# A change to a kernel

A Trainium2 kernel in raw Bass. Each change is traced through the code before it is run; then its result is given, and at the end why.

## The inputs

The reference program's inputs, by name, type and shape:

~~~text
x: float32 [6250, 128]
src: int32 [100000]
dst: int32 [100000]
edge_attr_32: float32 [100000, 32]
edge_weight: float32 [100000]
L0_gnn_W1: float32 [128, 128]
L0_gnn_b1: float32 [128]
L0_gnn_W2: float32 [128, 1]
L0_gnn_b2: float32 [1]
L0_gnn_W4: float32 [128, 128]
L0_gnn_b4: float32 [128]
L1_gnn_W0: float32 [128, 128]
L1_gnn_b0: float32 [128]
L1_gnn_W1: float32 [128, 128]
L1_gnn_b1: float32 [128]
L1_gnn_attention: float32 [2, 4, 32]
L1_gnn_scale: float32 [2, 4, 32]
L1_gnn_offset: float32 [2, 4, 32]
L2_gnn_Wq: float32 [128, 128]
L2_gnn_bq: float32 [128]
L2_gnn_Wk: float32 [128, 128]
L2_gnn_bk: float32 [128]
L2_gnn_Wv: float32 [128, 128]
L2_gnn_bv: float32 [128]
L2_gnn_We: float32 [32, 8]
L2_gnn_be: float32 [8]
L2_gnn_Wo: float32 [128, 128]
L2_gnn_bo: float32 [128]
L2_gnn_ln1_g: float32 [128]
L2_gnn_ln1_b: float32 [128]
L2_gnn_W1: float32 [128, 512]
L2_gnn_b1: float32 [512]
L2_gnn_W2: float32 [512, 128]
L2_gnn_b2: float32 [128]
L2_gnn_ln2_g: float32 [128]
L2_gnn_ln2_b: float32 [128]
L3_gnn_W1: float32 [128, 128]
L3_gnn_a_src1: float32 [4, 32]
L3_gnn_a_dst1: float32 [4, 32]
L3_gnn_b1: float32 [128]
L3_gnn_W2: float32 [128, 128]
L3_gnn_a_src2: float32 [4, 32]
L3_gnn_a_dst2: float32 [4, 32]
L3_gnn_b2: float32 [128]
~~~

## The kernel

This version passes the check below. Parts that the changes do not touch are left out, as marked.

~~~python
import concourse.bass as bass
from concourse import mybir
from contextlib import ExitStack
F32 = mybir.dt.float32
I32 = mybir.dt.int32
BF16 = mybir.dt.bfloat16
ALU = mybir.AluOpType
ACT = mybir.ActivationFunctionType
AX = mybir.AxisListType
N = 6250
E = 100000
D = 128
P = 128
CH = 784
EP = P * CH
B = 14
NG = CH // B
IT = NG // 2
NB = 49
NP = NB * P
KB = 7
KG = NB // KB
LASTV = E - (P - 1) * CH
ROWS = N - (NB - 1) * P
BIG = 1e30
BQ = EP // P
HEADS = [1, 4, 8, 4, 4]
HD1 = [129, 33, 17, 33, 33]
FW = [h * d for h, d in zip(HEADS, HD1)]
GW = [257, 136, 264, 136, 136]
VO = [128, 0, 128, 0, 0]
SW = [129, 136, 144, 136, 136]
ZW = [128, 0, 128, 4, 4]
GMAX, SMAX = max(GW), max(SW)
BIAS = ["L0_gnn_b1", "L0_gnn_W2", "L0_gnn_b4", "L1_gnn_b0", "L1_gnn_b1", "att", "scale0", "scale1",
        "offset0", "offset1", "L2_gnn_bq", "L2_gnn_bk", "L2_gnn_bv", "L2_gnn_bo", "L2_gnn_ln1_g",
        "L2_gnn_ln1_b", "L2_gnn_b2", "L2_gnn_ln2_g", "L2_gnn_ln2_b", "L3_gnn_b1", "L3_gnn_b2",
        "L3_gnn_a_src1", "L3_gnn_a_dst1", "L3_gnn_a_src2", "L3_gnn_a_dst2"]
class Steps:
    def __init__(self, sem, start=0):
        self.sem, self.base, self.k, self.it, self.per = sem, start, 0, None, 0
    def loop(self, it, per):
        self.it, self.per, self.k = it, per, 0
    def close(self, turns):
        assert self.k == self.per, (str(self.sem), self.k, self.per)
        self.base += turns * self.per
        self.it, self.k = None, 0
    def add(self, by=1):
        if self.it is None:
            self.base += by
        else:
            self.k += by
    def value(self):
        return self.base if self.it is None else self.it * self.per + (self.base + self.k)
def build(nc, a, out):
    with ExitStack() as ctx:
        def sb(name, shape, dt=F32):
            return ctx.enter_context(nc.sbuf_tensor(name, shape, dt))
        def sem(name):
            return ctx.enter_context(nc.semaphore(name))
        def dram(name, shape, dt=F32):
            return nc.dram_tensor(name, shape, dt, kind="Internal").ap()
# ... lines 63 to 76 left out
        rows = sb("rows", [P, 2 * B * GMAX])
        dstf = sb("dstf", [P, 2, B, D])
        sums = sb("sums", [P, 2 * B * SMAX])
        msg = sb("msg", [P, B * max(FW)])
        ebuf = sb("ebuf", [P, 8 * CH])
        X = sb("X", [P, NB, D])
# ... lines 83 to 93 left out
        bias = sb("bias", [P, len(BIAS), D])
# ... lines 95 to 98 left out
        WA = [sb(f"WA{p}", [P, 256 if p < 3 else 136]) for p in range(5)]
# ... lines 100 to 111 left out
        cg = sb("cg", [P, 2, B])
# ... lines 113 to 116 left out
        df = sb("df", [P, 8 * (B + 1)])
        ex = sb("ex", [P, 8 * (B + 1)])
        wt = sb("wt", [P, 2, B])
# ... lines 120 to 125 left out
        fixr = sb("fixr", [P, SMAX])
# ... lines 127 to 173 left out
        LB = CH // 7
        lowT = aflat[0:LB, o + 2 * CH:o + 2 * CH + 7 * P].rearrange("r (b c) -> r b c", b=7)
        ntile = B * P
        def hot(at, w):
            half = B * w // 2
            return rows[:, at:at + half].bitcast(BF16).rearrange("p (b w) -> p b w", b=B)
        def hot_turned(at, w):
            half = B * w // 2
            return rows[:, at:at + half].bitcast(BF16).rearrange("p (w b) -> p w b", b=B)
        hotL = [hot_turned(s * ntile // 2, P) for s in range(2)]
        same = [hot(ntile + s * ntile // 2, P) for s in range(2)]
        hotH = [hot_turned(2 * ntile + s * (B * NB // 2), NB) for s in range(2)]
        hotT = [sums[:, s * ntile:(s + 1) * ntile].rearrange("p (b w) -> p b w", b=B) for s in range(2)]
        cell = msg[:, 0:(B + 1) * NB].rearrange("p (b w) -> p b w", w=NB)
        picked = msg[:, (B + 1) * NB:(2 * B + 1) * NB].rearrange("p (b w) -> p b w", w=NB)
        sorted3 = rows[:, 0:CH * 3].rearrange("p (c k) -> p c k", k=3)
        chunkf = ebuf[:, 7 * CH + 4 * P:7 * CH + 4 * P + 8]
        psT = ctx.enter_context(nc.psum_tensor("psT", [P, 1024], F32))
        psM = ctx.enter_context(nc.psum_tensor("psM", [P, 4, 512], F32))
        psX = ctx.enter_context(nc.psum_tensor("psX", [P, 1024], F32))
        psMf = psM[:, :, :].rearrange("p a b -> p (a b)")
        mm256 = psMf[:, 0:KB * 256].rearrange("p (b d) -> p b d", d=256)
        mmX = psX[:, 0:KB * D].rearrange("p (b d) -> p b d", d=D)
        loaded = sem("loaded")
        attr_ready = sem("attr_ready")
        zeroed = sem("zeroed")
        slim_zeroed = sem("slim_zeroed")
        zero_tile = sem("zero_tile")
        pool_const = sem("pool_const")
        consts = sem("consts")
        dst_saved = sem("dst_saved")
        sampled = sem("sampled")
        samples_in = sem("samples_in")
# ... lines 207 to 240 left out
        msg_ready = sem("msg_ready")
        hold_step = sem("hold_step")
        acc_step = sem("acc_step")
# ... lines 244 to 263 left out
        dst_used = sem("dst_used")
        attr_landed = [sem(f"attr_landed{s}") for s in range(2)]
        attr_turned = sem("attr_turned")
        attr_copied = sem("attr_copied")
        ebias_done = sem("ebias_done")
        ebias_kept = sem("ebias_kept")
        scores_ready = sem("scores_ready")
        weights_ready = sem("weights_ready")
# ... lines 272 to 308 left out
        outp = sem("outp")
        def bb(name):
            return BIAS.index(name)
        def grp(it):
            return bass.ds(it * KB, KB)
        LOADS = 8 + len(BIAS) + 3 + 12 + 4
        block = ctx.enter_context(nc.Block())
        XS = [1, 1, 1, 3, 1, 0]
        ZW6 = ZW + [0]
        NAC = [0, 2, 2, 3, 1, 2]
        KD = [3, 23, 19, 32, 14, 16]
        MSG_PARTS = [1, 5, 9, 13]
        KE = [8, 18, 20, 18, 18]
        @block.sync
        def _(sp):
            n = [0]
            def load(dst_ap, src_ap):
                sp.dma_start(dst_ap, src_ap).then_inc(loaded, 16)
                n[0] += 1
            for q, by in ((search_used, 1), (nrow_used, 1), (group_over, 1), (n_stage, 1), (tab_saved, 16), (dtab_saved, 16),
                          (rows_used, 2), (sums_saved[0], 16), (sums_saved[1], 16),
                          (dst_used, 1), (attr_turned, 2), (attr_copied, 1), (ebias_done, 1), (ebias_kept, 1),
                          (hist_used, 2), (built, 2), (place_used, 2)):
                sp.sem_inc(q, by)
            sp.wait_ge(zero_tile, 5)
            load(dsti[0:P - 1, :], a["dst"][0:(P - 1) * CH].rearrange("(p c) -> p c", c=CH))
            load(dsti[P - 1:P, 0:LASTV], a["dst"][(P - 1) * CH:E].rearrange("(p c) -> p c", p=1))
            load(X[:, 0:NB - 1, :], a["x"][0:(NB - 1) * P, :].rearrange("(b p) d -> p b d", p=P))
            load(X[0:ROWS, NB - 1, :], a["x"][(NB - 1) * P:N, :])
            load(src[0:P - 1, 0:CH], a["src"][0:(P - 1) * CH].rearrange("(p c) -> p c", c=CH))
            load(src[P - 1:P, 0:LASTV], a["src"][(P - 1) * CH:E].rearrange("(p c) -> p c", p=1))
            load(ew[0:P - 1, :], a["edge_weight"][0:(P - 1) * CH].rearrange("(p c) -> p c", c=CH))
            load(ew[P - 1:P, 0:LASTV], a["edge_weight"][(P - 1) * CH:E].rearrange("(p c) -> p c", p=1))
            for k, name in enumerate(BIAS):
# ... lines 343 to 392 left out
            for s in range(2):
                sp.wait_ge(sort_out[s], 16 * B * IT)
            sp.dma_start(rows[:, 0:CH * 3], by_src.rearrange("(p c) k -> p (c k)", c=CH)).then_inc(sorted_in, 16)
            sp.wait_ge(ends1_copied, 1)
            sp.dma_start(ends_src.rearrange("(b p) o -> b (p o)", p=P), endT).then_inc(ends1_saved, 16)
            tab = Steps(n_stage, 1)
            for ph in range(6):
                if ph < 5:
                    with sp.Fori(0, KG) as it:
# ... lines 402 to 404 left out
                        sp.dma_start(table[ph].rearrange("(b p) w -> p b w", p=P)[:, grp(it), :],
                                     stage[:, 0:KB * GW[ph]].rearrange("p (b w) -> p b w", b=KB)).then_inc(tab_saved, 16)
                        if ZW[ph]:
                            sp.dma_start(dst_table[ph].rearrange("(b p) w -> p b w", p=P)[:, grp(it), :],
                                         zst[:, 0:KB * ZW[ph]].rearrange("p (b w) -> p b w", b=KB)).then_inc(dtab_saved, 16)
                    tab.close(KG)
                else:
# ... lines 412 to 425 left out
                if ZW[ph]:
# ... lines 427 to 429 left out
                    sp.wait_ge(scattered, 16 * NB * done)
                    sp.dma_start(view[:, 0, :], zrow[:, 0:ZW[ph]]).then_inc(zfirst_out, 16)
                    sp.wait_ge(zfirst_out, 16 * done)
                    if ZW[ph] == 4:
                        sp.wait_ge(tab_saved, 16 + 16 * KG * (ph + 1))
                        sp.wait_ge(dtab_saved, 16 + 16 * KG * done)
                        sp.dma_start(rows[:, 0:CH * 4], view.rearrange("p c d -> p (c d)")).then_inc(slim_in, 16)
                if ZW[ph] == D:
                    q = 1 + [0, 2].index(ph) * NG
                    with sp.Fori(0, IT) as it:
                        for s in range(2):
                            g = it * 2 + s
                            sp.wait_ge(dst_used, g + q)
                            sp.dma_start(dstf[:, s, :, :].rearrange("p b d -> p (b d)"),
                                         view[:, bass.ds(g * B, B), :].rearrange("p b d -> p (b d)")).then_inc(dst_landed[s], 16)
                if ph == 1:
                    sp.wait_ge(attr_ready, 32)
                    with sp.Fori(0, IT) as it:
                        for s in range(2):
                            g = it * 2 + s
                            sp.wait_ge(attr_turned, g + 1)
                            at = bass.ds(g * (B * 32), B * 32)
                            sp.dma_start(attr[0:P - 1, s, :], a["edge_attr_32"][0:(P - 1) * CH, :].rearrange("(p c) d -> p (c d)", c=CH)[:, at]).then_inc(attr_landed[s], 16)
                            sp.dma_start(attr[P - 1:P, s, :], attr_tail.rearrange("(p c) d -> p (c d)", p=1)[:, at]).then_inc(attr_landed[s], 16)
        @block.gpsimd
        def _(pool):
# ... lines 456 to 479 left out
            def scatter_turn(it, first=False):
                for s in range(2):
                    g = it * 2 + s
                    pool.wait_ge(place_ready, g + 1)
                    pool.sem_inc(pool_turn, 1)
                    for j in range(B):
                        pool.indirect_dma_start(by_src[:, :], bass.IndirectOffsetOnAxis(ap=place[:, s, j:j + 1], axis=0),
                                                payload[:, s, j, :], None).then_inc(sort_out[s], 16)
                    if s or not first:
                        pool.wait_ge(sort_out[1 - s], (it + s) * (16 * B))
                        pool.sem_inc(place_used, 1)
# ... lines 491 to 507 left out
            def gather_sums(p):
                nix.add()
                pool.wait_ge(last_staged, nix.value())
                pool.sem_inc(pool_turn, 1)
                pool.wait_ge(nrow_used, used.value())
                pool.sem_inc(pool_turn, 1)
                for b in range(KB):
                    pool.indirect_dma_start(nrow[:, b * SW[p]:(b + 1) * SW[p]], None, states[p][:, :],
                                            bass.IndirectOffsetOnAxis(ap=last_idx[:, b:b + 1], axis=0)).then_inc(nrow_in, 16)
                used.add()
# ... lines 518 to 591 left out
        def _(pe):
            def turn(blocks, src_of):
                for b in range(blocks):
                    last = pe.transpose(psT[:, b * P:(b + 1) * P], src_of(b), ident[:, :])
                return last
# ... lines 597 to 621 left out
            def prefixes(s):
                for i in range(B):
                    for k in range(2):
                        lo = max(i, 7 * k)
                        if lo < 7 * k + 7:
                            m = pe.matmul(psM[:, k, (lo - 7 * k) * NB:7 * NB].rearrange("p (c w) -> p c w", w=NB), hotL[s][:, :, i],
                                          hotH[s][:, :, i].unsqueeze(1).to_broadcast([P, 7 * k + 7 - lo, NB]),
                                          start=(i == 0), stop=(i == 7 * k + 6))
                m.then_inc(prefix_done, 1)
            def rank_turn(it, last=False):
                for s in range(2):
                    g = it * 2 + s
                    pe.wait_ge(cell_ready, g + 1)
                    for j in range(B):
                        t = psX[:, j // 7 * 512 + j % 7 * NB:j // 7 * 512 + (j % 7 + 1) * NB]
                        pe.matmul(t, hotT[s][:, j, :], cell[:, j, :], start=True, stop=False)
                        m = pe.matmul(t, same[s][:, j, :], hotH[s][:, :, j], start=False, stop=True)
                    m.then_inc(ranks_done, 1)
                    if not (last and s):
                        pe.wait_ge(built, g + 4)
                        prefixes(1 - s)
# ... lines 643 to 662 left out
            for ph in range(5):
# ... lines 664 to 714 left out
                if ph == 1:
                    with pe.Fori(0, IT) as it:
                        for s in range(2):
# ... lines 718 to 720 left out
                            for q in range(4):
                                w = P if q < 3 else 64
                                m = pe.transpose(psT[0:w, q * P:(q + 1) * P], attr[:, s, q * P:q * P + w], ident[:, :])
                            m.then_inc(attr_turned, 1)
                            pe.wait_ge(attr_copied, g + 2)
                            pe.wait_ge(ebias_kept, g + 1)
                            for q in range(4):
                                w = P if q < 3 else 64
                                m = pe.matmul(psX[:, q * 32:q * 32 + w // 4], attrT[0:w, q * P:(q + 1) * P], Web[0:w, 0:w // 4],
                                              start=True, stop=True)
                            m.then_inc(ebias_done, 1)
                H, F, d1 = HEADS[ph], FW[ph], HD1[ph]
                last = sums[:, (B + B - 1) * SW[ph]:2 * B * SW[ph]]
                pe.wait_ge(sums_ready, NG * (ph + 1))
                if ph == 0:
                    pe.matmul(psX[:, 0:F], chains[0][:, :], last[:, 0:F], start=True, stop=True).then_inc(st_carry, 1)
                    continue
                pe.wait_ge(st_diag, ph)
# ... lines 739 to 751 left out
        def _(act):
            step = Steps(act_step)
            act.wait_ge(lowT_done, 1)
            act.activation(lowT[:, 0:4, :].rearrange("r b c -> r (b c)"), psT[0:LB, 0:512], ACT.Copy)
            act.activation(lowT[:, 4:7, :].rearrange("r b c -> r (b c)"), psT[0:LB, 512:7 * P], ACT.Copy).then_inc(lowT_copied, 1)
            used = Steps(search_used, 1)
            act.wait_ge(coarse_done, 1)
            with act.Fori(0, KG) as it:
                used.loop(it, 1)
                act.wait_ge(search_used, used.value())
                act.sem_inc(act_step, 1)
                act.activation(last_idx[:, :], crsi[:, grp(it)], ACT.Copy).then_inc(search_idx, 1)
                used.add()
            used.close(KG)
            act.wait_ge(endsT_ready, 1)
            act.activation(endT, psT[0:NB, 0:P], ACT.Copy).then_inc(ends_copied, 1)
            act.wait_ge(index_ready, 1)
            act.wait_ge(ends1_T, 1)
            act.activation(endT, psT[0:NB, 0:P], ACT.Copy).then_inc(ends1_copied, 1)
            act.wait_ge(order_ready, 1)
            t = Steps(n_t)
            aq = Steps(n_act)
            ff = Steps(n_ff)
            for ph in range(6):
                def turned():
                    t.add()
                    act.wait_ge(n_t, t.value())
                    act.activation(xT[:, 0:512], psT[:, 0:512], ACT.Copy)
                    act.activation(xT[:, 512:KB * P], psT[:, 512:KB * P], ACT.Copy).then_inc(n_xT, 1)
                def call(o_ap, i_ap, f, **kw):
                    aq.add()
                    act.wait_ge(n_act, aq.value())
                    act.activation(o_ap, i_ap, f, **kw).then_inc(n_actd, 1)
                def root(k, n, e):
                    call(small[:, k, 0:n], small[:, k, 0:n], ACT.Sqrt, scale=n / (KB * D), bias=eps[:, e:e + 1])
                def sums_index(g):
                    act.activation(last_idx[:, :], nidx[:, 2 if ph == 2 else 0, grp(g)], ACT.Copy).then_inc(last_staged, 1)
                def features(g):
                    if ph:
# ... lines 791 to 798 left out
                    if ph == 3:
# ... lines 800 to 802 left out
                        for half in range(2):
                            for c in range(2):
                                for q in range(2):
                                    ff.add()
                                    act.wait_ge(n_ff, ff.value())
                                    act.activation(hT[:, half * 2 + c, q * 448:(q + 1) * 448], psM[:, c * 2 + q, 0:448], ACT.Gelu,
                                                   scale=1.0, bias=b1c[:, half * 2 + c:half * 2 + c + 1]).then_inc(n_gelu, 1)
                        root(1, KB, 0)
                        root(1, KB, 0)
# ... lines 812 to 818 left out
                    if ph in (1, 2, 3):
                        act.activation(X[:, grp(g), :], t1[:, :, 0:D], ACT.Copy).then_inc(n_kept, 1)
                def tables(g, ahead=False):
                    if ph == 1:
                        root(1, 28, 1)
                    if ph in (0, 2, 4) or ph == 3 and ahead:
                        act.wait_ge(group_over, g + (1 + KG * [0, 2, 3, 4].index(ph)))
                        act.sem_inc(act_step, 1)
                        act.activation(first_idx[:, :], nidx[:, 1, grp(g)], ACT.Copy).then_inc(first_staged, 1)
                if ph:
                    sums_index(0)
# ... lines 830 to 843 left out
                H, d1, F, W = HEADS[ph], HD1[ph], FW[ph], SW[ph]
                act.wait_ge(rows_used, 2 + ph * NG)
                source = src1 if ph == 1 else src
                for s in range(2):
                    act.activation(idx[:, s, :], source[:, s * B:(s + 1) * B], ACT.Copy).then_inc(idx_staged, 1)
                with act.Fori(0, IT) as it:
                    for s in range(2):
                        g = it * 2 + s
                        if ph == 1:
                            act.wait_ge(attr_turned, g + 3)
                            act.sem_inc(act_step, 1)
                            act.activation(attrT[:, 0:3 * P], psT[:, 0:3 * P], ACT.Copy)
                            act.activation(attrT[0:64, 3 * P:4 * P], psT[0:64, 3 * P:4 * P], ACT.Copy).then_inc(attr_copied, 1)
                        act.wait_ge(scores_ready, g + (1 + ph * NG))
                        if ph == 0:
                            act.activation(ex[:, s * B:(s + 1) * B], ex[:, s * B:(s + 1) * B], ACT.Exp, scale=-1.0, bias=b2b[:, 0:1]).then_inc(gate_ready, 1)
                            act.wait_ge(weights_ready, g + 1)
                            act.sem_inc(act_step, 1)
                            for j in range(B):
                                at = (s * B + j) * GW[0] + D
                                m = act.activation(msg[:, j * F:(j + 1) * F], rows[:, at:at + F], ACT.Copy, scale=wt[:, s, j:j + 1])
                                if j in MSG_PARTS[:-1]:
                                    m.then_inc(msg_ready, 1)
                            m.then_inc(rows_used, 1)
                        else:
                            n = H * (B + 1)
                            act.activation(ex[:, 0:n], df[:, 0:n], ACT.Exp).then_inc(weights_ready, 1)
                        act.wait_ge(rows_used, g + (3 + ph * NG))
                        act.sem_inc(act_step, 1)
                        act.activation(idx[:, s, :], source[:, bass.ds((g + 2) * B, B)], ACT.Copy).then_inc(idx_staged, 1)
                        act.wait_ge(sums_ready, g + (1 + ph * NG))
                        act.dma_start(states[ph][0:EP, :].rearrange("(p c) w -> p c w", c=CH)[:, bass.ds(g * B, B), :].rearrange("p b w -> p (b w)"),
                                      sums[:, s * B * W:(s + 1) * B * W]).then_inc(sums_saved[s], 16)
                if ph == 0:
                    continue
                act.wait_ge(st_diff, ph)
                act.activation(dflat[:, 1024:1024 + H * P], dflat[:, 1024:1024 + H * P], ACT.Exp).then_inc(st_exp, 1)
                act.wait_ge(st_turn, ph)
                for k in range(H // 4):
                    m = act.activation(dflat[:, 2048 + k * 512:2048 + (k + 1) * 512], psM[:, 2 + k, :], ACT.Copy)
                m.then_inc(st_copy, 1)
                act.wait_ge(fix_pair, ph)
                act.activation(fixm[:, 2:4, 0:H], fixm[:, 0:2, 0:H], ACT.Exp).then_inc(fix_exp, 1)
        @block.vector
        def _(dve):
            st = Steps(dve_step)
            def link(ins):
                ins.then_inc(dve_step, 1)
                st.add()
                dve.wait_ge(dve_step, st.value())
            def note(ins):
                ins.then_inc(dve_step, 1)
                st.add()
            def tell(ins, steps):
                ins.then_inc(steps.sem, 1)
                steps.add()
                dve.wait_ge(steps.sem, steps.value())
            def tt(o_, a_, b_, op):
                return dve.tensor_tensor(o_, a_, b_, op)
            def ts(o_, a_, s1, op0, s2=None, op1=None):
                if op1 is None:
                    return dve.tensor_scalar(o_, a_, s1, None, op0)
                return dve.tensor_scalar(o_, a_, s1, s2, op0, op1)
            def cp(o_, a_):
                return dve.tensor_scalar(o_, a_, 1.0, None, ALU.mult)
            def stt(o_, a_, s_, b_, op0, op1):
                return dve.scalar_tensor_tensor(o_, a_, s_, b_, op0, op1)
            def red(o_, a_, op=ALU.add):
                return dve.tensor_reduce(o_, a_, AX.X, op)
# ... lines 913 to 930 left out
            link(ts(tA, ident[:, :], dstF[:, 0:1], ALU.mult))
            dve.tensor_scalar(tB, ident[:, :], dstF[:, CH - 1:CH], None, ALU.mult).then_inc(diag_ready, 1)
            link(dve.tensor_copy(chunkf[:, 0:1], fixi[:, 0:1]))
            link(dve.tensor_copy(fixi[:, 0:1], dstF[:, 0:1]))
            dve.tensor_scalar(fixi[:, 1:2], dstF[:, 0:1], 1.0, None, ALU.add).then_inc(first_ready, 1)
            link(dve.memset(cont[:, 0:1], 0.0))
            link(tt(cont[:, 1:CH], dstF[:, 1:CH], dstF[:, 0:CH - 1], ALU.is_equal))
            link(dve.tensor_copy(colf[:, :], coli))
            def chain_masks(k, first, last):
                link(stt(chains[k][:, :], psX[:, 0:P], last, tmpm, ALU.is_equal, ALU.mult))
                link(stt(fars[k][:, :], psX[:, P:2 * P], first, tmp2, ALU.is_equal, ALU.mult))
                link(ts(fars[k][:, :], fars[k][:, :], -1.0, ALU.add, BIG, ALU.mult))
# ... lines 943 to 964 left out
            GS = NG // KG
            use = Steps(search_used, 1)
            with dve.Fori(0, KG) as it:
                use.loop(it, 1)
                st.loop(it, KB - 1)
                for k in range(GS):
# ... lines 971 to 973 left out
                    tt(hotL[s], lowb[:, ce].unsqueeze(1).to_broadcast([P, P, B]), numbers, ALU.is_equal)
                    tt(hotH[s], highb[:, ce].unsqueeze(1).to_broadcast([P, NB, B]), numbers[:, 0:NB, :], ALU.is_equal).then_inc(hist_ready, 1)
                dve.wait_ge(search_rows, it * (16 * KB) + 16 * KB)
                for b in range(KB):
# ... lines 978 to 985 left out
            dve.wait_ge(hist_done, 1)
            dve.tensor_copy(cnt, psM[:, 0, 0:NB]).then_inc(base_asked, 1)
            dve.wait_ge(base_asked, 1)
            dve.wait_ge(base_sums, 1)
            link(dve.tensor_tensor_scan(incl, ones[:, 0:NB], psX[:, 64:64 + NB], 0.0, ALU.mult, ALU.add))
            link(tt(incl, incl, psX[:, 64:64 + NB], ALU.subtract))
            dve.tensor_tensor(base, incl, psX[:, 0:NB], ALU.add).then_inc(base_ready, 1)
            dve.wait_ge(base_ready, 1)
            def build(g, it1, s):
                ce = bass.ds(g * B, B)
                link(cp(lowg[:, :], lowf[:, ce]))
                tt(hotL[s], lowb[:, ce].unsqueeze(1).to_broadcast([P, P, B]), numbers, ALU.is_equal)
                tt(hotH[s], highb[:, ce].unsqueeze(1).to_broadcast([P, NB, B]), numbers[:, 0:NB, :], ALU.is_equal)
                dve.wait_ge(low_landed[s], it1 * 16 + 16)
                ts(hotT[s], dstf[:, s, :, :], nodef[:, 0:1], ALU.is_equal)
                for j in range(B):
                    m = stt(same[s][:, j, :], dstf[:, s, j, :], lowg[:, j:j + 1], tmpm, ALU.is_equal, ALU.mult)
                m.then_inc(built, 1)
                dve.wait_ge(built, g + 3)
            def place_turn(it, last=False):
                for s in range(2):
# ... lines 1007 to 1025 left out
                    link(red(spot[:, :], picked))
                    cp(place[:, s, :], spot[:, :]).then_inc(place_ready, 1)
                    dve.wait_ge(place_ready, g + 1)
            dve.wait_ge(hist_used, 2 * IT + 2)
# ... lines 1030 to 1050 left out
            link(tt(chunkf[:, 1:2], fixr[:, 0:1], chunkf[:, 0:1], ALU.min))
            dve.tensor_scalar(fixi[:, 1:2], chunkf[:, 1:2], -1.0, None, ALU.add).then_inc(index_ready, 1)
            dve.wait_ge(index_ready, 1)
            dve.wait_ge(sorted_in, 16)
# ... lines 1055 to 1064 left out
            link(ts(tA, ident[:, :], cslast[:, 0:1], ALU.mult))
            dve.tensor_scalar(tB, ident[:, :], cslast[:, 1:2], None, ALU.mult).then_inc(diag1_ready, 1)
            dve.tensor_tensor(endf, base, cnt, ALU.add).then_inc(ends1_ready, 1)
            dve.wait_ge(ends1_ready, 1)
# ... lines 1069 to 1074 left out
            link(tt(chunkf[:, 1:2], fixr[:, 0:1], chunkf[:, 0:1], ALU.min))
            dve.tensor_scalar(fixi[:, 2:3], chunkf[:, 1:2], -1.0, None, ALU.add).then_inc(order_ready, 1)
            dve.wait_ge(order_ready, 1)
            dve.wait_ge(zeroed, 16 * NG)
            dve.wait_ge(attr_ready, 32)
            aq = Steps(n_act)
# ... lines 1081 to 1091 left out
            def bcol(name):
                return bias[:, bb(name), :].unsqueeze(1).to_broadcast([P, KB, D])
            def h4(ap, h):
                return ap.rearrange("p b (h d) -> p b h d", h=h)
            def sm(k, h):
                return small[:, k, 0:KB * h].rearrange("p (b h) -> p b h", h=h)
            def ask(ins):
                ins.then_inc(n_act, 1)
                aq.add()
                ad.add()
                dve.wait_ge(n_actd, ad.value())
            def norm(t, tmp, h, o_, last=None):
                n = D // h
                full = [P, KB, h, n]
# ... lines 1106 to 1108 left out
                link(tt(h4(tmp, h), h4(t, h), h4(t, h), ALU.mult))
                ask(red(sm(1, h), h4(tmp, h)))
                link(dve.reciprocal(sm(1, h), sm(1, h)))
                m = tt(h4(o_, h), h4(t, h), sm(1, h).unsqueeze(3).to_broadcast(full), ALU.mult)
                if last is None:
                    link(m)
                else:
                    tell(m, last)
            nscat = 0
            for ph in range(6):
                if ph < 5:
                    st4 = stage[:, 0:KB * GW[ph]].rearrange("p (b w) -> p b w", b=KB)
                    if ph == 0:
                        link(dve.memset(st4[:, :, 256:257], 1.0))
                    elif ph == 2:
                        link(dve.memset(h4(st4[:, :, D:GW[2]], 8)[:, :, :, 16:17], 1.0))
                    else:
                        link(dve.memset(h4(st4[:, :, 0:132], 4)[:, :, :, 32:33], 1.0))
                if ph > 0:
                    R = nrow[:, 0:KB * SW[ph - 1]].rearrange("p (b w) -> p b w", b=KB)
                    H, d1, F = HEADS[ph - 1], HD1[ph - 1], FW[ph - 1]
                def features(g, first=False, between=None):
                    Xg = X[:, grp(g), :]
                    Ag = aux[:, grp(g), 0:D]
                    if not first and ph < 5:
                        dve.wait_ge(n_t, tn.value())
                    if ph in (1, 2, 3) and not first or ph in (2, 3, 4) and first:
                        dve.wait_ge(n_kept, kp.value())
                    kp.add(int(ph in (1, 2, 3)))
# ... lines 1138 to 1213 left out
                    def spread_free():
                        dve.wait_ge(dtab_saved, g * 16 + (16 + 16 * KG * nscat))
                        dve.wait_ge(group_over, g + (1 + KG * nscat))
# ... lines 1217 to 1269 left out
                n = H * (B + 1)
                def hb(ap):
                    return ap[:, 0:n].rearrange("p (h b) -> p h b", h=H)
                if ZW[ph] == 4:
                    dve.wait_ge(slim_in, 16 * (ph - 2))
                    z = rows[:, 0:CH * 4].rearrange("p (c h) -> p c h", h=4)
                    for h in range(4):
                        m = dve.tensor_tensor_scan(ebuf[:, h * CH:(h + 1) * CH], cont[:, :], z[:, :, h], 0.0, ALU.mult, ALU.add)
                        if h < 3:
                            link(m)
                    m.then_inc(slim_done, 1)
                    dve.wait_ge(slim_done, ph - 2)
                e3 = ebuf[:, :].rearrange("p (h c) -> p h c", c=CH)
                for s in range(2):
                    dve.wait_ge(sums_saved[s], 16 + 16 * IT * ph)
                link(dve.memset(sums[:, (2 * B - 1) * W:2 * B * W], 0.0))
                link(dve.memset(dstf[:, 1, B - 1, :], 0.0)) if ZW[ph] == D else None
                link(dve.memset(mx[:, :], 0.0))
                kept = Steps(ebias_kept, 1)
                du = Steps(dst_used, 1 + NG * [0, 0, 1, 0, 0][ph])
                su = Steps(sums_ready, NG * ph)
                ru = Steps(rows_used, 2 + NG * ph)
                sr = Steps(scores_ready, NG * ph)
                holds = Steps(hold_step, (B - 1) * NG * [0, 0, 1, 0, 0][ph])
                accs = Steps(acc_step, (B - 1) * NG * ph)
                parts = Steps(msg_ready)
                wide = int(ZW[ph] == D)
                def expect(g, s, between=None):
                    copied = cp(cg[:, s, :], (cont1 if ph == 1 else cont)[:, bass.ds(g * B, B)])
                    if between:
                        note(copied)
                        between()
                    else:
                        link(copied)
                    if ph:
                        link(ts(hb(nf)[:, :, 1:B + 1], cg[:, s, :].unsqueeze(1).to_broadcast([P, H, B]), -1.0, ALU.add, BIG, ALU.mult))
                def hold(s, j):
                    prev = dstf[:, s, j - 1, :] if j else dstf[:, 1 - s, B - 1, :]
                    if j:
                        dve.wait_ge(hold_step, holds.value())
                    m = stt(dstf[:, s, j, :], prev, cg[:, s, j:j + 1], dstf[:, s, j, :], ALU.mult, ALU.add)
                    if j < B - 1:
                        m.then_inc(hold_step, 1)
                        holds.add()
                    else:
                        m.then_inc(dst_used, 1)
                        du.add()
                def turn(it, last):
                    for s in range(2):
                        g = it * 2 + s
                        ahead = not (last and s)
                        G3 = rows[:, s * B * GW[ph]:(s + 1) * B * GW[ph]].rearrange("p (b w) -> p b w", b=B)
                        S3 = sums[:, s * B * W:(s + 1) * B * W].rearrange("p (b w) -> p b w", b=B)
                        Sp = sums[:, ((2 - s) * B - 1) * W:(2 - s) * B * W]
                        ce = bass.ds(g * B, B)
                        if ph == 1:
                            dve.wait_ge(ebias_done, g + 2)
                            tell(tt(e3[:, :, ce], psX[:, 0:8 * B].rearrange("p (b h) -> p h b", h=8),
                                    beb[:, :].unsqueeze(2).to_broadcast([P, 8, B]), ALU.add), kept)
                        dve.wait_ge(rows_landed[s], it * (16 * B) + (16 * B + ph * IT * 16 * B))
                        if ph == 0:
                            G1 = G3[:, :, 0:D]
                            link(tt(G1, dstf[:, s, :, :], G1, ALU.subtract))
                            link(stt(G1, G1, 0.0, bias[:, bb("L0_gnn_W2"), :].unsqueeze(1).to_broadcast([P, B, D]), ALU.max, ALU.mult))
                            tell(red(ex[:, s * B:(s + 1) * B], G1), sr)
                            if ahead:
                                expect(g + 1, 1 - s)
                            dve.wait_ge(gate_ready, g + 1)
                            link(ts(wt[:, s, :], ex[:, s * B:(s + 1) * B], 1.0, ALU.add))
                            tell(dve.reciprocal(wt[:, s, :], wt[:, s, :]), wr)
                            dve.wait_ge(sums_saved[s], it * 16 + 16)
                        else:
                            note(cp(hb(sc)[:, :, 0], hb(mx)[:, :, B]))
                            s3 = hb(sc)[:, :, 1:B + 1]
                            if ph == 1:
                                link(cp(s3, G3[:, :, 132:136].rearrange("p b h -> p h b")))
                            if ph == 2:
                                link(tt(G3[:, :, 0:D], G3[:, :, 0:D], dstf[:, s, :, :], ALU.mult))
                                link(red(s3.rearrange("p h b -> p b h"), h4(G3[:, :, 0:D], 8)))
                                link(stt(s3, s3, 0.25, e3[:, :, ce], ALU.mult, ALU.add))
                            if ph >= 3:
                                link(tt(s3, G3[:, :, 132:136].rearrange("p b h -> p h b"), e3[:, 0:4, ce], ALU.add))
                                link(stt(s3, s3, 0.2, s3, ALU.mult, ALU.max))
                            link(dve.tensor_tensor_scan(fm[:, 0:n], nf[:, 0:n], sc[:, 0:n], 0.0, ALU.add, ALU.max))
                            link(dve.tensor_tensor_scan(mx[:, 0:n][:, ::-1], nf[:, 1:n + 1][:, ::-1], fm[:, 0:n][:, ::-1], 0.0, ALU.add, ALU.max))
                            tell(tt(df[:, 0:n], sc[:, 0:n], mx[:, 0:n], ALU.subtract), sr)
                            def keep_max():
                                dve.wait_ge(sums_saved[s], it * 16 + (16 + 16 * IT * ph))
                                link(cp(S3[:, :, F:F + H].rearrange("p b h -> p h b"), hb(mx)[:, :, 1:B + 1]))
                            if ahead:
                                expect(g + 1, 1 - s, between=keep_max)
                            else:
                                keep_max()
                            dve.wait_ge(weights_ready, g + (1 + NG * ph))
                            e3x = hb(ex)[:, :, 1:B + 1]
                            if ph == 1:
                                link(tt(e3x, e3x, ew[:, ce].unsqueeze(1).to_broadcast([P, H, B]), ALU.mult))
                            note(tt(fixr[:, 0:F].rearrange("p (h d) -> p h d", h=H), Sp[:, 0:F].rearrange("p (h d) -> p h d", h=H),
                                    hb(ex)[:, :, 0].unsqueeze(2).to_broadcast([P, H, d1]), ALU.mult))
                            tell(tt(msg[:, 0:B * F].rearrange("p (b h d) -> p b h d", b=B, h=H), h4(G3[:, :, V:V + F], H),
                                    e3x.rearrange("p h b -> p b h").unsqueeze(3).to_broadcast([P, B, H, d1]), ALU.mult), ru)
                            dve.wait_ge(dve_step, st.value())
                        if wide and ahead:
                            nxt = (it + s) * 16 + (16 + 16 * IT * [0, 0, 1][ph])
                            dve.wait_ge(dst_landed[1 - s], nxt)
                        for j in range(B):
                            if ph == 0 and j in [0] + [k + 1 for k in MSG_PARTS[:-1]]:
                                if j <= MSG_PARTS[-2]:
                                    parts.add()
                                    dve.wait_ge(msg_ready, parts.value())
                                else:
                                    dve.wait_ge(rows_used, g + 3)
                            if j:
                                dve.wait_ge(acc_step, accs.value())
                                prev = S3[:, j - 1, 0:F]
                            else:
                                prev = fixr[:, 0:F] if ph else Sp[:, 0:F]
                            m = stt(S3[:, j, 0:F], prev, cg[:, s, j:j + 1], msg[:, j * F:(j + 1) * F], ALU.mult, ALU.add)
                            if j < B - 1:
                                m.then_inc(acc_step, 1)
                                accs.add()
                            else:
                                m.then_inc(sums_ready, 1)
                                su.add()
                            if wide and ahead:
                                hold(1 - s, j)
                        dve.wait_ge(sums_ready, su.value())
                        if wide and ahead:
                            dve.wait_ge(dst_used, du.value())
                wr = Steps(weights_ready)
                expect(0, 0)
                if wide:
                    dve.wait_ge(dst_landed[0], 16 + 16 * IT * [0, 0, 1][ph])
                    for j in range(B):
                        hold(0, j)
                    dve.wait_ge(dst_used, du.value())
                counts = ((st, KE[ph]), (kept, 2 * int(ph == 1)), (du, 2 * wide), (su, 2), (ru, 2 * int(ph > 0)), (sr, 2),
                          (wr, 2 * int(ph == 0)), (holds, 2 * (B - 1) * wide), (accs, 2 * (B - 1)), (parts, 6 * int(ph == 0)))
# ... lines 1408 to 1415 left out
                if ph == 0:
                    dve.wait_ge(st_carry, 1)
                    dve.wait_ge(fix_in, 16)
                    dve.tensor_tensor(fixr[:, 0:F], fixr[:, 0:F], psX[:, 0:F], ALU.add).then_inc(fix_ready, 1)
                    dve.wait_ge(fix_ready, 1)
                    continue
# ... lines 1422 to 1428 left out
                link(red(fixk[:, 0:H], vv, ALU.max))
                dve.tensor_tensor(vv, vv, fixk[:, 0:H].unsqueeze(2).to_broadcast(three), ALU.subtract).then_inc(st_diff, 1)
                dve.wait_ge(fix_in, 16 * (ph + 1))
                link(tt(fixk[:, 8:8 + H], fixk[:, 0:H], fixr[:, F:F + H], ALU.max))
                link(tt(fixm[:, 0, 0:H], fixr[:, F:F + H], fixk[:, 8:8 + H], ALU.subtract))
                dve.tensor_tensor(fixm[:, 1, 0:H], fixk[:, 0:H], fixk[:, 8:8 + H], ALU.subtract).then_inc(fix_pair, 1)
                dve.wait_ge(fix_exp, ph)
                dve.wait_ge(st_carry, ph + 1)
                def hd(ap):
                    return ap.rearrange("p (h d) -> p h d", h=H)
                link(tt(hd(msg[:, 0:F]), hd(psX[:, 0:F]), fixm[:, 3, 0:H].unsqueeze(2).to_broadcast([P, H, d1]), ALU.mult))
                link(tt(hd(fixr[:, 0:F]), hd(fixr[:, 0:F]), fixm[:, 2, 0:H].unsqueeze(2).to_broadcast([P, H, d1]), ALU.mult))
                link(tt(fixr[:, 0:F], fixr[:, 0:F], msg[:, 0:F], ALU.add))
                dve.tensor_copy(fixr[:, F:F + H], fixk[:, 8:8 + H]).then_inc(fix_ready, 1)
                dve.wait_ge(fix_ready, ph + 1)
_IN = ["x", "src", "dst", "edge_attr_32", "edge_weight", "L0_gnn_W1", "L0_gnn_b1", "L0_gnn_W2", "L0_gnn_b2",
# ... lines 1445 to 1449 left out
def kernel(**inputs):
# ... lines 1451 to 1460 left out
    attention, scale, offset = (_np.asarray(inputs["L1_gnn_" + n]) for n in ("attention", "scale", "offset"))
# ... lines 1462 to 1467 left out
    for n, v in named.items():
        v = _np.ascontiguousarray(v)
        arrays[f"in_{n}"] = v
        args[n] = nc.dram_tensor(f"in_{n}", v.shape, _mybir.dt.from_np(v.dtype), kind="ExternalInput").ap()
    out = nc.dram_tensor("out_x", (6250, 128), _mybir.dt.float32, kind="ExternalOutput").ap()
# ... lines 1473 to 1475 left out
~~~

## The check

Each version is built for the chip and then run in the instruction-level simulator with its race detector on. The run must end, and the outputs must be finite and agree with the reference within bounds. A version can fail by a data race, a semaphore race, a deadlock, NaN or inf, wrong values, a read of memory that it has not written, or a refusal by the build. The simulator fills memory that was never written with NaN and refuses most reads of bytes that still belong to an earlier tile.

## Change 1, to the kernel above

~~~diff
--- before.py
+++ after.py
@@ -188,10 +188,15 @@
         picked = msg[:, (B + 1) * NB:(2 * B + 1) * NB].rearrange("p (b w) -> p b w", w=NB)
         sorted3 = rows[:, 0:CH * 3].rearrange("p (c k) -> p c k", k=3)
         chunkf = ebuf[:, 7 * CH + 4 * P:7 * CH + 4 * P + 8]
-        psT = ctx.enter_context(nc.psum_tensor("psT", [P, 1024], F32))
-        psM = ctx.enter_context(nc.psum_tensor("psM", [P, 4, 512], F32))
-        psX = ctx.enter_context(nc.psum_tensor("psX", [P, 1024], F32))
-        psMf = psM[:, :, :].rearrange("p a b -> p (a b)")
+        psA = ctx.enter_context(nc.psum_tensor("psA", [P, 4096], F32))
+        psMf = psA[:, 0:2048]
+        psM = psMf.rearrange("p (a b) -> p a b", b=512)
+        psT = psA[:, 2048:3072]
+        psX = psA[:, 3072:4096]
+        msgp = psA[:, 0:B * max(FW)]
+        exq = psA[:, B * max(FW):B * max(FW) + 8 * (B + 1)]
+        held = psA[:, 2048:2048 + B * D].rearrange("p (b d) -> p b d", d=D)
+        w2p = psA[:, 2048 + B * D:2048 + B * D + D]
         mm256 = psMf[:, 0:KB * 256].rearrange("p (b d) -> p b d", d=256)
         mmX = psX[:, 0:KB * D].rearrange("p (b d) -> p b d", d=D)
         loaded = sem("loaded")
@@ -327,7 +332,7 @@
                 n[0] += 1
             for q, by in ((search_used, 1), (nrow_used, 1), (group_over, 1), (n_stage, 1), (tab_saved, 16), (dtab_saved, 16),
                           (rows_used, 2), (sums_saved[0], 16), (sums_saved[1], 16),
-                          (dst_used, 1), (attr_turned, 2), (attr_copied, 1), (ebias_done, 1), (ebias_kept, 1),
+                          (dst_used, 2), (attr_turned, 2), (attr_copied, 1), (ebias_done, 1), (ebias_kept, 1),
                           (hist_used, 2), (built, 2), (place_used, 2)):
                 sp.sem_inc(q, by)
             sp.wait_ge(zero_tile, 5)
@@ -861,13 +866,13 @@
                             act.sem_inc(act_step, 1)
                             for j in range(B):
                                 at = (s * B + j) * GW[0] + D
-                                m = act.activation(msg[:, j * F:(j + 1) * F], rows[:, at:at + F], ACT.Copy, scale=wt[:, s, j:j + 1])
+                                m = act.activation(msgp[:, j * F:(j + 1) * F], rows[:, at:at + F], ACT.Copy, scale=wt[:, s, j:j + 1])
                                 if j in MSG_PARTS[:-1]:
                                     m.then_inc(msg_ready, 1)
                             m.then_inc(rows_used, 1)
                         else:
                             n = H * (B + 1)
-                            act.activation(ex[:, 0:n], df[:, 0:n], ACT.Exp).then_inc(weights_ready, 1)
+                            act.activation(exq[:, 0:n], df[:, 0:n], ACT.Exp).then_inc(weights_ready, 1)
                         act.wait_ge(rows_used, g + (3 + ph * NG))
                         act.sem_inc(act_step, 1)
                         act.activation(idx[:, s, :], source[:, bass.ds((g + 2) * B, B)], ACT.Copy).then_inc(idx_staged, 1)
@@ -1283,10 +1288,11 @@
                 for s in range(2):
                     dve.wait_ge(sums_saved[s], 16 + 16 * IT * ph)
                 link(dve.memset(sums[:, (2 * B - 1) * W:2 * B * W], 0.0))
-                link(dve.memset(dstf[:, 1, B - 1, :], 0.0)) if ZW[ph] == D else None
+                link(dve.memset(held[:, B - 1, :], 0.0)) if ZW[ph] == D else None
+                link(cp(w2p, bias[:, bb("L0_gnn_W2"), :])) if ph == 0 else None
                 link(dve.memset(mx[:, :], 0.0))
                 kept = Steps(ebias_kept, 1)
-                du = Steps(dst_used, 1 + NG * [0, 0, 1, 0, 0][ph])
+                du = Steps(dst_used, 2 + NG * [0, 0, 1, 0, 0][ph])
                 su = Steps(sums_ready, NG * ph)
                 ru = Steps(rows_used, 2 + NG * ph)
                 sr = Steps(scores_ready, NG * ph)
@@ -1304,10 +1310,10 @@
                     if ph:
                         link(ts(hb(nf)[:, :, 1:B + 1], cg[:, s, :].unsqueeze(1).to_broadcast([P, H, B]), -1.0, ALU.add, BIG, ALU.mult))
                 def hold(s, j):
-                    prev = dstf[:, s, j - 1, :] if j else dstf[:, 1 - s, B - 1, :]
+                    prev = held[:, j - 1, :] if j else held[:, B - 1, :]
                     if j:
                         dve.wait_ge(hold_step, holds.value())
-                    m = stt(dstf[:, s, j, :], prev, cg[:, s, j:j + 1], dstf[:, s, j, :], ALU.mult, ALU.add)
+                    m = stt(held[:, j, :], prev, cg[:, s, j:j + 1], dstf[:, s, j, :], ALU.mult, ALU.add)
                     if j < B - 1:
                         m.then_inc(hold_step, 1)
                         holds.add()
@@ -1329,8 +1335,8 @@
                         dve.wait_ge(rows_landed[s], it * (16 * B) + (16 * B + ph * IT * 16 * B))
                         if ph == 0:
                             G1 = G3[:, :, 0:D]
-                            link(tt(G1, dstf[:, s, :, :], G1, ALU.subtract))
-                            link(stt(G1, G1, 0.0, bias[:, bb("L0_gnn_W2"), :].unsqueeze(1).to_broadcast([P, B, D]), ALU.max, ALU.mult))
+                            link(tt(G1, held, G1, ALU.subtract))
+                            link(stt(G1, G1, 0.0, w2p.unsqueeze(1).to_broadcast([P, B, D]), ALU.max, ALU.mult))
                             tell(red(ex[:, s * B:(s + 1) * B], G1), sr)
                             if ahead:
                                 expect(g + 1, 1 - s)
@@ -1344,7 +1350,7 @@
                             if ph == 1:
                                 link(cp(s3, G3[:, :, 132:136].rearrange("p b h -> p h b")))
                             if ph == 2:
-                                link(tt(G3[:, :, 0:D], G3[:, :, 0:D], dstf[:, s, :, :], ALU.mult))
+                                link(tt(G3[:, :, 0:D], G3[:, :, 0:D], held, ALU.mult))
                                 link(red(s3.rearrange("p h b -> p b h"), h4(G3[:, :, 0:D], 8)))
                                 link(stt(s3, s3, 0.25, e3[:, :, ce], ALU.mult, ALU.add))
                             if ph >= 3:
@@ -1361,12 +1367,12 @@
                             else:
                                 keep_max()
                             dve.wait_ge(weights_ready, g + (1 + NG * ph))
-                            e3x = hb(ex)[:, :, 1:B + 1]
+                            e3x = hb(exq)[:, :, 1:B + 1]
                             if ph == 1:
                                 link(tt(e3x, e3x, ew[:, ce].unsqueeze(1).to_broadcast([P, H, B]), ALU.mult))
                             note(tt(fixr[:, 0:F].rearrange("p (h d) -> p h d", h=H), Sp[:, 0:F].rearrange("p (h d) -> p h d", h=H),
-                                    hb(ex)[:, :, 0].unsqueeze(2).to_broadcast([P, H, d1]), ALU.mult))
-                            tell(tt(msg[:, 0:B * F].rearrange("p (b h d) -> p b h d", b=B, h=H), h4(G3[:, :, V:V + F], H),
+                                    hb(exq)[:, :, 0].unsqueeze(2).to_broadcast([P, H, d1]), ALU.mult))
+                            tell(tt(msgp[:, 0:B * F].rearrange("p (b h d) -> p b h d", b=B, h=H), h4(G3[:, :, V:V + F], H),
                                     e3x.rearrange("p h b -> p b h").unsqueeze(3).to_broadcast([P, B, H, d1]), ALU.mult), ru)
                             dve.wait_ge(dve_step, st.value())
                         if wide and ahead:
@@ -1384,7 +1390,7 @@
                                 prev = S3[:, j - 1, 0:F]
                             else:
                                 prev = fixr[:, 0:F] if ph else Sp[:, 0:F]
-                            m = stt(S3[:, j, 0:F], prev, cg[:, s, j:j + 1], msg[:, j * F:(j + 1) * F], ALU.mult, ALU.add)
+                            m = stt(S3[:, j, 0:F], prev, cg[:, s, j:j + 1], msgp[:, j * F:(j + 1) * F], ALU.mult, ALU.add)
                             if j < B - 1:
                                 m.then_inc(acc_step, 1)
                                 accs.add()
~~~

### Trace

1. The hunks in order.
 - PSUM: one psA of 4096 fp32. psM is 0:2048, psT 2048:3072, psX 3072:4096. New views are msgp, exq, held and w2p.
 - `dst_used` gets initial value 2 instead of 1.
 - ACT: phase 0 messages go to msgp instead of msg; the Exp goes to exq instead of ex.
 - DVE setup: the zeroing moves to `held[:, B - 1, :]`, a copy fills w2p, and `du` starts at 2.
 - `hold` writes held, reading held and dstf.
 - Phases 0 and 2 read held for scores; phase 0 reads w2p.
 - Weights are read from exq; messages are written to and read from msgp.

2. Does it fit? psA is 4096 * 4 = 16384 bytes, all eight banks. FW = [129, 132, 136, 132, 132], so msgp is 0:1904 and exq 1904:2024, inside banks 0 to 3. held is 2048:3840, w2p 3840:3968, in banks 4 to 7. No two new views overlap, and all end within 4096. The old tensors used 2 + 4 + 2 banks, so nothing grows.

3. Is any operand illegal? The Trainium skill's PSUM page allows one PSUM tensor input per VectorE instruction and 4-byte writes. `hold` reads prev in PSUM, dstf in SBUF. `tt(G1, held, G1)` has one. `stt(G1, G1, 0.0, w2p...)` has one. The edge-weight product reads exq with `ew` in SBUF. The fixr product reads Sp in SBUF and exq. The message product reads G3 and e3x, writing msgp. The accumulation reads S3, Sp or fixr, and msgp. All are fp32, each with at most one PSUM tensor input. GpSimd and DMA touch none of the new views. Legal.

4. Is held written before it is read? The memset covers held[13]; `hold(0, 0)` reads it as prev and writes held[0]. Each `hold(0, j)` then reads held[j-1], up to 13. The score read of turn 0 comes after `dve.wait_ge(dst_used, du.value())`. During turn g the score read is linked before `hold(1 - s, 0)` overwrites held[0]. At j=0 prev is held[13], which still carries the last edge of group g and is replaced only at j=13. The single held buffer therefore serves all turns. The last turn has no `ahead`, so nothing overwrites it. w2p is linked before the loop and lies behind held.

5. Does dst_used = 2 let a load overwrite live data? Phase 0 has q = 1. g=0 waits 1 and g=1 waits 2, both immediate, into slots 0 and 1. g=2 waits 3, reached when hold of group 0 increments 2 to 3. Score reads no longer touch dstf, so slot 0 is free then. Middle g=30 waits 31, reached after hold of group 28, also slot 0. Last g=55 waits 56, after hold of group 53. After 56 holds the value is 58. Phase 2 has q=57: g=0 waits 57, g=1 waits 58, and `du` starts at 2+56 = 58. The counts agree. DVE's landed waits remain before each hold.

6. Does slot 1 still have earlier readers when g=1 is loaded at once? The sorting use of dstf precedes the `sort_out` waits quoted in sync for the full 16*B*IT, which depend on place_ready, after built. The phase 0 load follows those. Closed by that chain.

7. Do held and w2p collide with PE work on psT and psX? The printed PE work inside an edge loop is only for `ph == 1`, where ZW is 0 and held is unused. The end-of-phase matmul to psX waits `sums_ready, NG * (ph + 1)`, after the last score read of held. Work in features and spread_rows before the loop is partly left out and is not guessed at.

8. Phases 1 to 4, exq and msgp: ACT writes exq in bank 3 after scores_ready. DVE meanwhile runs expect and keep_max, both in SBUF, then waits `weights_ready`. ACT's next Exp needs the next scores_ready, which DVE issues after all 14 accumulations, since `dve.wait_ge(sums_ready, su.value())` stands between. No overlap is found here. The counts in KE are unchanged because no link was added inside turn.

9. Phase 0, msgp: who is in which bank when? ACT writes `msgp[:, j * F:(j + 1) * F]` with F=129. j=0 is 0:129, j=1 129:258, j=2 258:387, j=3 387:516, so the first three lie in bank 0 and j=3 begins there. ACT increments msg_ready at j in [1, 5, 9], then runs on with no wait on DVE. DVE waits at j=0 for msg_ready 1, then reads msgp[0:129] and [129:258]. The addresses are disjoint from those ACT is writing.

10. Are disjoint addresses enough? In SBUF, where msg was, they were. In PSUM, the Trainium skill's PSUM page says two different engines touching one bank and 32-partition quadrant at once raise a collision, disjoint columns included, reads and writes alike. After msg_ready=1, DVE's reads of j=0 and j=1 in bank 0 and ACT's writes of j=2 and j=3 in bank 0 are ordered by no semaphore. All 128 partitions are used by both.

11. Is a later part better separated? Second part: msg_ready=2 after j=5 (645:774, bank 1). DVE then reads j=2..5 (258:774) while ACT writes j=6 at 774:903, also bank 1. Third: j=9 is 1161:1290, bank 2; ACT proceeds to j=10 at 1290:1419, bank 2. Each boundary falls inside a bank. Only from j=10 does the `rows_used, g + 3` wait cover all ACT writes. Turn 0: rows_used starts at 2 and reaches 3 at ACT's last message. This happens in every one of the 56 turns.

12. Could another wait separate them? DVE's `acc_step` and `hold_step` waits are on its own increments, and ACT waits for neither within its 14-message loop. The next wait in ACT after the loop is rows_used, its own increment. Nothing closes the overlap.

13. Weighing: space, operands, held reuse and dst_used counts hold. The partial hand-over of messages, safe in SBUF, becomes an unordered same-bank access between ScalarE and VectorE from the first turn of phase 0. The forecast is a PSUM bank conflict reported as a data race. The remaining uncertainty is in whether the detector judges by bank for this pair.

Verdict before the run: it fails with a data race (chance of passing: 12 in 100).

### Result

The version failed with a data race.

~~~text
PsumBankConflict: PSUM bank conflict (core 0): DVE READ(psA) and the earlier Activation WRITE(psA) both use PSUM bank 0, partitions 0-31, and nothing orders them: the earlier instruction is Activation instruction #39 and engine DVE is only synchronized with Activation instructions through #37.
Prior Instruction I-2587 : ACT Activation out=[dt.float32@psA_set+387:[[4096, 128], [1, 129]]] in=[dt.float32@rows_set+899:[[7392, 128], [1, 129]], 0, dt.float32@wt_set+3:[[28, 128], [1, 1]], 0] func=ActivationFunctionType.Copy 
Current Instruction I-4252 : DVE TensorScalarPtr wait:S[msg_ready]>=R[DVE_tmp_4249] out=[dt.float32@sums_set:[[4032, 128], [1, 129]]] in=[dt.float32@sums_set+3483:[[4032, 128], [1, 129]], dt.float32@cg_set:[[28, 128], [1, 1]], dt.float32@psA_set:[[4096, 128], [1, 129]]] op0=AluOpType.mult reverse0=False op1=AluOpType.add reverse1=False apply_transpose=False is_tensor_scalar_addr=False is_scalar_tensor_tensor=True is_tensor_tensor_scan=False negate_second_output=False  update:S[acc_step]++1
~~~

## Trying a fix

Steps 9 and 10 found it. Activation's write is `msgp` column 387, so j=3 (3 * 129), which still begins in bank 0. DVE's read is `psA` column 0, the j=0 accumulation behind the first `msg_ready`. Moving `msg` to `msgp` set it off; DVE needs `rows_used` at g + 3 before j=0.

~~~diff
--- before.py
+++ after.py
@@ -1379,4 +1379,6 @@
                             nxt = (it + s) * 16 + (16 + 16 * IT * [0, 0, 1][ph])
                             dve.wait_ge(dst_landed[1 - s], nxt)
+                        if ph == 0:
+                            dve.wait_ge(rows_used, g + 3)
                         for j in range(B):
                             if ph == 0 and j in [0] + [k + 1 for k in MSG_PARTS[:-1]]:
~~~

ACT raises `rows_used` to g + 3 on its fourteenth message, without needing DVE's accumulation, so the wait ends and orders all message writes before the reads. The next messages follow `weights_ready`, after those reads. The old `msg_ready` waits and Steps counts stay valid. The main risk is a hidden fault: slot 1 of `dstf` is loaded earlier in phase 2, and `held` shares banks with work in left-out lines. Chance of passing: 80 in 100.

The patched version passed the check.

The pass confirms that ordering all fourteen `msgp` writes before the first accumulation removes the conflict; a chip run was not made. The wait cures the fault but over-orders: it gives up the phase 0 overlap of ACT's messages with DVE's accumulation and leaves the three `msg_ready` waits redundant. The cause's "DVE needs `rows_used` at g + 3" is too strong, since a hand-over in parts would also do if each wait let DVE read only from banks that ACT had finished writing. No other printed place needs mending.

## Why change 1 failed

The rule that decides the case is in the message and in the Trainium skill's PSUM page: two engines must be ordered per bank and 32-partition quadrant, not per address. Before the change `msg` was in SBUF, where disjoint columns were enough for the hand-over in parts.

A chip would be harmed if the accesses overlap in time (not run): the page reports a collision error and wrong data for the reader.

The trace in hindsight. The forecast was right, and steps 9 and 10 decided it. Step 11's later pairs, j=6 at 774:903 in bank 1 and j=10 at 1290:1419 in bank 2, recount correctly but are not named by the message. Step 6 leaned on the build and place turns, which are printed only in part, and step 7 left the unseen features and spread_rows work open. The result settles step 13's doubt: the checker does judge this ACT and DVE pair by bank. The failure itself does not settle the `held` reuse or the `dst_used` counts. The patched version keeps both and passed, which agrees with steps 4 and 5 but tests neither alone.

To carry over. When a buffer that one engine fills and another drains in parts moves from SBUF to PSUM, check that at each hand-over the reader touches no 2 KiB bank and 32-partition quadrant that the writer may still be writing, or hand the whole buffer over at once, because unordered accesses to disjoint columns of one bank and quadrant can still collide.
